# A change to a kernel

A Trainium2 kernel in raw Bass. Each change is traced through the code before it is run; then its result is given, and at the end why.

## The inputs

The reference program's inputs, by name, type and shape:

~~~text
L0_attn_x: float32 [8, 1024, 256]
L0_attn_W1: float32 [256, 1024]
L0_attn_b1: float32 [1024]
L0_attn_W2: float32 [256, 256]
L0_attn_b2: float32 [256]
L0_attn_gamma: float32 [256]
L0_attn_beta: float32 [256]
L0_ffn_ln1_g: float32 [256]
L0_ffn_ln1_b: float32 [256]
L0_ffn_w1: float32 [1024, 256]
L0_ffn_b1: float32 [1024]
L0_ffn_ln2_g: float32 [1024]
L0_ffn_ln2_b: float32 [1024]
L0_ffn_w2: float32 [256, 1024]
L0_ffn_b2: float32 [256]
~~~

## The kernel

This version passes the check below.

~~~python
import numpy as np
import concourse.bass as bass
from concourse import mybir
from contextlib import ExitStack
F32 = mybir.dt.float32
F32R = mybir.dt.float32r
BF16 = mybir.dt.bfloat16
ALU = mybir.AluOpType
ACT = mybir.ActivationFunctionType
P = 128
NB, SEQ, D = 8, 1024, 256
HEADS, DH = 16, 16
HID = 1024
EPS = 1e-5
DC = D // P
HC = HID // P
T = SEQ // P
HPC = P // DH
HALF = 512
NH = SEQ // HALF
PAIR = 2 * P
NP = T // 2
PARTS = 2
QROWS = PARTS * DH
TERMS = PARTS * QROWS
PAIRS = HEADS // 2
PPC = PAIRS // DC
BANK_PAIR = (0, 2, 1, 3)
GROUPS = DC * NH * 2 * T
PHASE = GROUPS // DC
RUN = 2 * T
ROUND = 1.5 * 2.0 ** 23
WROTE = 16 * PARTS
K_STACKED = 16 * 6
Q_STACKED = 16 * 4
ROUNDS = GROUPS // 2
WARM = (26, 8)
TABLE = (
    "zt.0",
    "zs.0 zt.1",
    "",
    "a.0",
    "zs.1",
    "a.1",
    "zs.2 zs.3 zt.2",
    "vs.1 a.2 zt.3",
    "a.3",
    "",
    "px y.1 u.1.1 u.1.0",
    "",
    "k.1.0 q.1.0 y.0",
    "",
    "u.0.0",
    "",
    "",
    "k.1.1",
    "q.1.1",
    "",
    "u.0.1 y.2",
    "f1.0.0",
    "",
    "f1.0.1 f1.1.0 f1.1.1 f1.2.0 f1.2.1 gelu.0 y.3 ln2.0 f1.3.0",
    "f1.3.1",
    "nrm2.0",
    "f1.4.0",
    "g.0.0",
    "g.0.1 f1.4.1",
    "",
    "f1.5.0 f2.0 f1.5.1",
    "gelu.1 f1.6.0 g.1.0 gelu.2 g.1.1 ln2.1 f1.6.1",
    "nrm2.1",
    "f2.1",
    "g.2.0 f1.7.0",
    "",
    "",
    "ln1 g.2.1 f1.7.1",
    "",
    "xn.0 ln2.2 f2.2",
    "g.3.0",
    "g.3.1 nrm2.2 xt.0",
    "xn.1 f2.3",
    "",
    "g.4.0 g.4.1",
    "xt.1",
    "xn.2 f2.4 xt.2",
    "",
    "k.0.0",
    "g.5.0",
    "g.5.1 gelu.3 v.0 xn.3 v.1",
    "f2.5",
    "ln2.3",
    "xt.3 v.2",
    "nrm2.3",
    "q.0.0 g.6.0",
    "",
    "k.0.1 g.6.1",
    "q.0.1",
    "f2.6",
    "g.7.0 v.3",
    "g.7.1",
    "",
    "vs.0 f2.7",
)
def parsed(row):
    return [(n.split(".")[0], *map(int, n.split(".")[1:])) for n in row.split()]
SLOTS = [parsed(row) for row in TABLE]
assert len(SLOTS) == GROUPS
OPENING = parsed("ln1 xn.0 xn.1 xt.0 xt.1 xn.2 k.0.0 q.0.0 xt.2 xn.3 v.0 xt.3 v.1 k.0.1 q.0.1 v.2 v.3 vs.0")
CLOSING = {25: parsed("zs.0 zt.0 zt.1"), 26: parsed("a.0"), 27: parsed("zs.1"), 28: parsed("a.1")}
POST = ("zt", "zs", "a")
def is_next(s):
    return s[0] in ("ln1", "xn", "xt", "v") or s[0] in ("k", "q", "vs") and s[1] == 0
FILLERS = ("zt", "a", "u", "f1", "g", "f2", "xt", "k", "q", "v")
ORDER = [s for g in range(GROUPS) for s in SLOTS[g]]
assert sorted(OPENING) == sorted(s for s in ORDER if is_next(s))
CLOSED = [s for n in sorted(CLOSING) for s in CLOSING[n]]
def steps_of(b, n):
    for g in (2 * n, 2 * n + 1):
        for s in SLOTS[g]:
            x = b + 1 if is_next(s) else b - 1 if s[0] in POST else b
            if 0 <= x < NB:
                yield x, s
    if b == NB - 1:
        for s in CLOSING.get(n, ()):
            yield b, s
REMAINING = [s for s in ORDER if s[0] in POST and s not in CLOSED]
SEQUENCE = ([(0, s) for s in OPENING] + [xs for b in range(NB) for n in range(ROUNDS) for xs in steps_of(b, n)]
            + [(NB - 1, s) for s in REMAINING])
PIECES = [xs for xs in SEQUENCE if xs[1][0] in FILLERS]
PLACE = {xs: n for n, xs in enumerate(PIECES)}
assert len(PLACE) == len(PIECES) and len(set(SEQUENCE)) == len(SEQUENCE) == NB * len(ORDER)
OPENED = sum(s[0] in FILLERS for s in OPENING)
assert not any(s[0] in FILLERS for n in range(2) for _, s in steps_of(0, n))
def in_order(*steps):
    places = [ORDER.index((n.split(".")[0], *map(int, n.split(".")[1:]))) for n in steps]
    assert places == sorted(places), steps
assert CLOSED.index(("a", 0)) < CLOSED.index(("zs", 1)) and min(CLOSING) >= 3 * RUN // 2 + 1
assert max(g for g in range(GROUPS) if {("f2", 3), ("f1", T - 1, 1)} & set(SLOTS[g])) < 2 * min(CLOSING)
in_order("a.0", "zs.2")
in_order("a.1", "zs.3")
in_order("a.3", "y.0", "f1.1.1", "y.3")
in_order("a.3", "px", "y.1", "ln1")
in_order("px", "y.2", "f1.5.1", "ln1", "xn.0")
in_order("px", "f2.0")
for _n in ("k.1.0", "q.1.0", "k.1.1", "q.1.1", "u.0.0", "u.0.1", "u.1.0", "u.1.1"):
    in_order("a.3", _n, "f1.0.0")
for _i in range(NP):
    in_order(f"y.{_i}", f"f1.{_i}.0")
    in_order(f"nrm2.{_i}", f"g.{2 * _i}.0", f"g.{2 * _i}.1", f"f2.{2 * _i}",
             f"g.{2 * _i + 1}.0", f"g.{2 * _i + 1}.1", f"f2.{2 * _i + 1}")
for _i in range(NP):
    in_order(f"g.{_i}.1", f"xt.{_i}")
in_order("vs.1", "f1.4.0")
in_order("g.5.1", "v.0")
Y_ORDER = [s[1] for s in ORDER if s[0] == "y"]
def bank_of(x, step):
    return PLACE[x, step] % 2
def turn_of(x, step):
    return PLACE[x, step] // 2 + 1
def hybrid_block_kernel(nc, x, W1, b1, b1c, W2, b2, gamc, betc, l1gc, l1bc, w1T, fb1, l2gc, l2bc, w2T, fb2, out):
    xv = x.rearrange("b (p t) d -> b p t d", p=P)
    ov = out.rearrange("b (p t) d -> b p t d", p=P)
    kd = [nc.dram_tensor(f"k_scratch{c}", [HPC, QROWS, SEQ], F32, kind="Internal").ap() for c in range(DC)]
    qd = [nc.dram_tensor(f"q_scratch{c}", [HPC, QROWS, SEQ], F32, kind="Internal").ap() for c in range(DC)]
    ctx = ExitStack()
    with ctx:
        top = [nc.sbuf_base + (-nc.sbuf_base) % 64]
        def at(name, shape, dt, offset):
            return nc.alloc_sbuf_tensor_at(name, shape, dt, offset=offset)
        def sb(name, shape, dt):
            offset = top[0]
            size = int(np.prod(shape[1:])) * (2 if dt == BF16 else 4)
            top[0] = offset + size + (-size) % 32
            return at(name, shape, dt, offset)
        QS = sb("QS", [P, PPC, SEQ], F32R)
        ks_at = top[0]
        KS = sb("KS", [P, PAIRS, SEQ], F32R)
        V = sb("V", [P, T, HEADS // 2, 3 * DH], F32)
        uz_at = top[0]
        uz = sb("uz", [P, DC, SEQ], F32)
        attn_at = top[0]
        attn = sb("attn", [P, 3, 4, HALF], F32)
        W1h = sb("W1h", [P, DC, 4 * D], F32R)
        W1l = sb("W1l", [P, DC, 4 * D], F32R)
        Wq1 = sb("Wq1", [P, DC, HID], F32R)
        Wq2 = sb("Wq2", [P, HC, D], F32R)
        W2h = sb("W2h", [P, DC, D], F32R)
        W2l = sb("W2l", [P, DC, D], F32R)
        vraw_at = top[0]
        vraw = sb("vraw", [P, T, D], F32)
        hid45 = at("hid45", [P, 2, HID], F32, vraw_at)
        hid67 = sb("hid67", [P, 2, HID], F32)
        xh_at = top[0]
        xp = sb("xp", [P, NP, 2, DC, PAIR], F32R)
        hid03 = at("hid03", [P, 4, HID], F32, xh_at)
        hT_at = top[0]
        yT = sb("yT", [P, 2, DC, PAIR], F32R)
        hg_at = top[0]
        hgh = sb("hgh", [P, 2, HALF], F32R)
        hgl = sb("hgl", [P, 2, HALF], F32R)
        part_at = top[0]
        part = sb("part", [P, T, D], F32)
        xin_at = top[0]
        xin = sb("xin", [P, T, D], F32)
        yX = at("yX", [P, NP - 2, 2, DC, PAIR], F32R, xin_at)
        fb1b = sb("fb1b", [P, HID], F32)
        kst = sb("kst", [P, PARTS, HALF], F32R)
        qst = sb("qst", [P, PARTS, HALF], F32R)
        normed = sb("normed", [P, 2, D], F32)
        tmp = sb("tmp", [P, HALF], F32)
        bvb = sb("bvb", [P, D], F32)
        cst = sb("cst", [P, D], F32)
        ident = sb("ident", [P, P], F32)
        b1s = sb("b1s", [P, 4 * DC], F32)
        gam = sb("gam", [P, DC], F32)
        bet = sb("bet", [P, DC], F32)
        l1g = sb("l1g", [P, DC], F32)
        l1b = sb("l1b", [P, DC], F32)
        l2g = sb("l2g", [P, HC], F32)
        l2b = sb("l2b", [P, HC], F32)
        epst = sb("epst", [P, 2 * T], F32)
        mhalf = sb("mhalf", [P, 2 * T], F32)
        st1 = sb("st1", [P, T, 6], F32)
        mv1 = sb("mv1", [P, T, 2], F32)
        rp1 = sb("rp1", [P, 2 * T], F32)
        rs1 = sb("rs1", [P, 2 * T], F32)
        rat = sb("rat", [P, T], F32)
        ratq = sb("ratq", [P, T], F32)
        st2 = sb("st2", [P, 2, 2, 6], F32)
        mv2 = sb("mv2", [P, 2, 2], F32)
        rp2 = sb("rp2", [P, 2], F32)
        rs2 = sb("rs2", [P, 2], F32)
        st3 = sb("st3", [P, 2, 6], F32)
        mv3 = sb("mv3", [P, T, 2], F32)
        rp3 = sb("rp3", [P, 2], F32)
        rs3 = sb("rs3", [P, T], F32)
        asum = sb("asum", [P, 2], F32)
        cm = sb("cm", [P, 2], F32)
        scl = sb("scl", [P, 2], F32)
        cq = sb("cq", [P, 2], F32)
        zX = at("zX", [P, 2, DC, PAIR], F32R, hg_at)
        w1raw = at("w1raw", [P, DC, 4 * D], F32, attn_at)
        wfraw = at("wfraw", [P, DC, HID], F32, ks_at + 4 * PPC * SEQ)
        wsraw = at("wsraw", [P, HC, D], F32, ks_at + 4 * PPC * SEQ + 4 * DC * HID)
        w2raw = at("w2raw", [P, DC * D], F32, hT_at)
        b2b = at("b2b", [P, D], F32, hT_at + 4 * DC * D)
        fb2b = at("fb2b", [P, D], F32, hT_at + 4 * (DC + 1) * D)
        bcasts = at("bcasts", [P, 2 * DC + HC, P], F32, uz_at)
        ones = at("ones", [P, P], F32, uz_at + 4 * (2 * DC + HC) * P)
        onesm = at("onesm", [P, P], F32, uz_at + 4 * (2 * DC + HC + 1) * P)
        junk = at("junk", [P, HC * D], F32, part_at)
        w2g = tmp
        SP = ctx.enter_context(nc.psum_tensor("scores", [P, 4, HALF], F32))
        OP = ctx.enter_context(nc.psum_tensor("outs", [P, 2, HALF], F32))
        FP = ctx.enter_context(nc.psum_tensor("fill", [P, 2, HALF], F32))
        def sem(name):
            return ctx.enter_context(nc.semaphore(name))
        s_w1 = sem("w1_loaded")
        s_w1s = sem("w1_split")
        s_b1 = sem("projection_biases_loaded")
        s_wf = sem("wf_loaded")
        s_ws = sem("ws_loaded")
        s_vec = sem("vectors_loaded")
        s_abs = sem("abs_summed")
        s_tot = sem("abs_total")
        s_ident = sem("identity_made")
        s_const = sem("pool_constants")
        s_ones = sem("ones_made")
        s_bc = sem("setup_operands")
        s_tern = sem("ternary_weights")
        s_cmm = sem("setup_products")
        s_setup = sem("setup_done")
        s_x = sem("x_loaded")
        s_norm = sem("normed_pair")
        s_mv1, s_rs1 = sem("input_moments"), sem("input_rstd")
        s_rat = sem("ratio_of_rstds")
        s_mv2, s_rs2 = sem("hidden_moments"), sem("hidden_rstd")
        s_mv3, s_rs3 = sem("z_moments"), sem("z_rstd")
        s_fill = [sem("filled0"), sem("filled1")]
        s_evac = [sem("evacuated0"), sem("evacuated1")]
        s_xh = sem("x_high_part")
        s_split = sem("qk_split")
        s_kw = sem("k_parts_written")
        s_qw = sem("q_parts_written")
        s_kst = [[[sem(f"k_stacked{c}_{h}_{o}") for o in range(2)] for h in range(NH)] for c in range(DC)]
        s_qst = [[sem(f"q_stacked{h}_{o}") for o in range(2)] for h in range(NH)]
        s_v = sem("v_ready")
        s_score = sem("scores_ready")
        s_silu = sem("attn_ready")
        s_av = sem("av_done")
        s_z = sem("z_ready")
        s_zs = sem("z_split")
        s_ht = sem("h_split")
        s_gelu = sem("gelu_done")
        s_hn = sem("hidden_normed")
        s_hg = sem("hidden_split")
        s_out = sem("out_written")
        block = ctx.enter_context(nc.Block())
        def wait_filled(eng, x, step):
            eng.wait_ge(s_fill[bank_of(x, step)], turn_of(x, step))
        def wait_evacuated(eng, x, step):
            eng.wait_ge(s_evac[bank_of(x, step)], turn_of(x, step))
        def y_of(i):
            return yT if i in (0, NP - 1) else yX[:, i - 1, :, :, :]
        def z_of(x, i):
            return (yT, yT, zX, yT)[i] if x == NB - 1 else (yT, zX, yT, zX)[i]
        def hid_pair(i):
            return hid03[:, 2 * i:2 * i + 2, :] if i < NP // 2 else (hid45, hid67)[i - NP // 2][:, :, :]
        def hid_of(t):
            return hid_pair(t // 2)[:, t % 2, :]
        def normed_of(x, i):
            return tmp[:, :].rearrange("p (j n) -> p j n", j=2) if (x, i) == (0, 1) else normed[:, :, :]
        def attn_of(g):
            return attn[:, 2 if g % 2 else g // 2 % 2, :, :]
        def last_opened(bank):
            return [s for s in OPENING if s[0] in FILLERS and bank_of(0, s) == bank][-1]
        @block.sync
        def _(sp):
            def load_x(b):
                for ts in (slice(0, T // 2), slice(T // 2, T)) if b == 0 else (slice(0, T),):
                    sp.dma_start(xin[:, ts, :], xv[b, :, ts, :]).then_inc(s_x, 16)
            def write_parts(x, c, h):
                if x and h == 0:
                    sp.wait_ge(s_score, 2 * GROUPS * (x - 1) + 2 * PHASE * (c + 1))
                cols = slice(h * HALF, (h + 1) * HALF)
                n = 2 * (NH * c + h)
                sp.wait_ge(s_split, 8 * x + n + 1)
                for r in range(PARTS):
                    sp.dma_start(kd[c][:, r * DH:(r + 1) * DH, cols], kst[:, r, :].bitcast(F32)).then_inc(s_kw, 16)
                sp.wait_ge(s_split, 8 * x + n + 2)
                for r in range(PARTS):
                    sp.dma_start(qd[c][:, r * DH:(r + 1) * DH, cols], qst[:, r, :].bitcast(F32)).then_inc(s_qw, 16)
            def load_k(x, c, h, o):
                sp.wait_ge(s_kw, 4 * WROTE * x + WROTE * (NH * c + h + 1))
                pairs = slice(c * PPC + o, (c + 1) * PPC, 2)
                cols = slice(h * HALF, (h + 1) * HALF)
                kv = kd[c].rearrange("(e w) r n -> e r w n", e=2)
                for e in range(2):
                    for at_row, first, rows in ((0, 0, QROWS), (QROWS, DH, DH), (QROWS + DH, 0, DH)):
                        sp.dma_start(KS[e * TERMS + at_row:e * TERMS + at_row + rows, pairs, cols].bitcast(F32),
                                     kv[e, first:first + rows, o::2, cols]).then_inc(s_kst[c][h][o], 16)
            def load_q(x, c, h, o):
                if x or c:
                    user = GROUPS * x if c else GROUPS * (x - 1) + PHASE
                    sp.wait_ge(s_score, 2 * (user + RUN * (h + 1)))
                sp.wait_ge(s_qw, 4 * WROTE * x + WROTE * (NH * c + h + 1))
                cols = slice(h * HALF, (h + 1) * HALF)
                qv = qd[c].rearrange("(e w) r n -> e r w n", e=2)
                for e in range(2):
                    for at_row in (0, QROWS):
                        sp.dma_start(QS[e * TERMS + at_row:e * TERMS + at_row + QROWS, o::2, cols].bitcast(F32),
                                     qv[e, :, o::2, cols]).then_inc(s_qst[h][o], 16)
            def store(x, i):
                wait_evacuated(sp, x, ("a", 2 * i + 1))
                ts = slice(i * T // 2, (i + 1) * T // 2)
                sp.dma_start(ov[x, :, ts, :], part[:, ts, :]).then_inc(s_out, 16)
            def body(b):
                if b:
                    for i in range(2):
                        store(b - 1, i)
                for h in range(NH):
                    write_parts(b, 1, h)
                    if b == 0 and h == 0:
                        sp.wait_ge(s_tern, 2)
                    for o in range(2):
                        load_k(b, 1, h, o)
                for h in range(NH):
                    for o in range(2):
                        load_q(b, 1, h, o)
                if b < NB - 1:
                    wait_evacuated(sp, b, ("f1", T - 3, 1))
                    load_x(b + 1)
                    for h in range(NH):
                        write_parts(b + 1, 0, h)
                        for o in range(2):
                            load_k(b + 1, 0, h, o)
                        for o in range(2):
                            load_q(b + 1, 0, h, o)
            load_x(0)
            sp.dma_start(w1raw[:, :, :], W1.rearrange("(c p) n -> p c n", p=P)).then_inc(s_w1, 16)
            sp.dma_start(b1s[:, :], b1c).then_inc(s_b1, 16)
            sp.dma_start(bvb[:, :], b1[D:2 * D].partition_broadcast(P)).then_inc(s_b1, 16)
            sp.dma_start(wfraw[:, :, :], w1T.rearrange("(c p) n -> p c n", p=P)).then_inc(s_wf, 16)
            sp.dma_start(wsraw[:, :, :], w2T.rearrange("(c p) n -> p c n", p=P)).then_inc(s_ws, 16)
            sp.dma_start(w2raw[:, :].rearrange("p (c n) -> p c n", c=DC), W2.rearrange("(c p) n -> p c n", p=P)).then_inc(s_vec, 16)
            for dst, src in ((gam, gamc), (bet, betc), (l1g, l1gc), (l1b, l1bc), (l2g, l2gc), (l2b, l2bc)):
                sp.dma_start(dst[:, :], src).then_inc(s_vec, 16)
            for dst, src in ((fb1b, fb1), (b2b, b2), (fb2b, fb2)):
                sp.dma_start(dst[:, :], src.partition_broadcast(P)).then_inc(s_vec, 16)
            for h in range(NH):
                write_parts(0, 0, h)
                for o in range(2):
                    load_k(0, 0, h, o)
                    if h or o:
                        load_q(0, 0, h, o)
            for b in range(NB):
                body(b)
            for i in range(2):
                store(NB - 1, i)
            sp.wait_ge(s_out, 32 * NB)
        @block.gpsimd
        def _(pool):
            nc.gpsimd.memset(ident[:, :], 0.0)
            nc.gpsimd.memset(epst[:, :], EPS).then_inc(s_const, 1)
            nc.gpsimd.memset(mhalf[:, :], -0.5).then_inc(s_const, 1)
            pool.drain()
            nc.gpsimd.affine_select(out=ident[:, :], in_=ident[:, :], compare_op=ALU.not_equal, fill=1.0,
                                    base=0, pattern=[[-1, P]], channel_multiplier=1).then_inc(s_ident, 1)
            nc.gpsimd.tensor_tensor(rs1[:, 0:T // 2], epst[:, 0:T // 2], mhalf[:, 0:T // 2], ALU.pow)
            def rsqrt(out_ap, in_ap, tmp_ap, n, done):
                nc.gpsimd.tensor_tensor(tmp_ap, in_ap, epst[:, 0:n], ALU.add)
                pool.drain()
                nc.gpsimd.tensor_tensor(out_ap, tmp_ap, mhalf[:, 0:n], ALU.pow).then_inc(done, 1)
            def input_rstd(b):
                for hf in range(2) if b == 0 else ():
                    ts = slice(hf * T // 2, (hf + 1) * T // 2)
                    pool.wait_ge(s_mv1, hf + 1)
                    nc.gpsimd.tensor_tensor(rp1[:, ts], mv1[:, ts, 1], epst[:, ts], ALU.add)
                    pool.drain()
                    nc.gpsimd.tensor_tensor(rs1[:, ts], rp1[:, ts], mhalf[:, ts], ALU.pow).then_inc(s_rs1, 1)
                if b:
                    pool.wait_ge(s_mv1, b + 2)
                if b:
                    nc.gpsimd.tensor_tensor(rp1[:, 0:T], mv1[:, :, 1], epst[:, 0:T], ALU.add)
                    pool.drain()
                    nc.gpsimd.tensor_tensor(rs1[:, 0:T], rp1[:, 0:T], mhalf[:, 0:T], ALU.pow).then_inc(s_rs1, 1)
                nc.gpsimd.tensor_tensor(rp1[:, T:2 * T], rp1[:, 0:T], epst[:, 0:T], ALU.mult)
                pool.drain()
                nc.gpsimd.tensor_tensor(rp1[:, T:2 * T], rp1[:, T:2 * T], mv1[:, :, 1], ALU.add)
                pool.drain()
                nc.gpsimd.tensor_tensor(rs1[:, T:2 * T], rp1[:, T:2 * T], mhalf[:, T:2 * T], ALU.pow)
                pool.drain()
                nc.gpsimd.tensor_tensor(rat[:, :], rs1[:, 0:T], rs1[:, T:2 * T], ALU.mult)
                pool.drain()
                nc.gpsimd.tensor_tensor(rat[:, :], rat[:, :], rp1[:, 0:T], ALU.mult).then_inc(s_rat, 1)
            def step(x, kind, *a):
                if kind in ("zt", "ln2", "ln1"):
                    pool.drain()
                if kind == "zt":
                    pool.wait_ge(s_mv3, NP * x + a[0] + 1)
                    rsqrt(rs3[:, 2 * a[0]:2 * a[0] + 2], mv3[:, 2 * a[0]:2 * a[0] + 2, 1], rp3[:, :], 2, s_rs3)
                elif kind == "ln2":
                    pool.wait_ge(s_mv2, NP * x + a[0] + 1)
                    rsqrt(rs2[:, :], mv2[:, :, 1], rp2[:, :], 2, s_rs2)
                elif kind == "ln1":
                    input_rstd(x)
            pool.wait_ge(s_const, 2)
            step(0, "ln1")
            nc.gpsimd.memset(V[:, :, :, :], 0.0).then_inc(s_const, 1)
            for b in range(NB):
                for n in range(ROUNDS):
                    for x, s in steps_of(b, n):
                        step(x, *s)
            for s in REMAINING:
                step(NB - 1, *s)
        @block.scalar
        def _(act):
            def silu_group(b, g):
                for hf in range(2):
                    act.wait_ge(s_score, 2 * GROUPS * b + 2 * g + hf + 1)
                    nc.scalar.activation(attn_of(g)[:, 2 * hf:2 * hf + 2, :], SP[:, 2 * hf:2 * hf + 2, :],
                                         ACT.Silu).then_inc(s_silu, 1)
            def project(x, step, out_ap, col):
                wait_filled(act, x, step)
                k = bank_of(x, step)
                nc.scalar.activation(out_ap, FP[:, k, :], ACT.Silu, bias=b1s[:, col:col + 1]).then_inc(s_evac[k], 1)
            def place_v(x, c):
                wait_evacuated(act, x, ("v", NP - 1))
                if x:
                    act.wait_ge(s_av, GROUPS * (x - 1) + PHASE * (c + 1))
                pairs = slice(c * HPC // 2, (c + 1) * HPC // 2)
                src = vraw[:, :, c * P:(c + 1) * P].rearrange("p t (j o d) -> p t j o d", o=2, d=DH)
                for o in range(2):
                    ins = nc.scalar.activation(V[:, :, pairs, 2 * o * DH:2 * o * DH + DH], src[:, :, :, o, :], ACT.Silu)
                ins.then_inc(s_v, 1)
            def step(x, kind, *a):
                me = (kind, *a)
                if kind == "xt":
                    wait_filled(act, x, me)
                    k, i = bank_of(x, me), a[0]
                    nc.scalar.activation(xp[:, i, 0, :, :],
                                         FP[:, k, :].rearrange("p (c n) -> p c n", c=DC), ACT.Copy).then_inc(s_xh, 1)
                elif kind in ("k", "q"):
                    c, h = a
                    dst, wrote = (kst, s_kw) if kind == "k" else (qst, s_qw)
                    if x or c or h:
                        act.wait_ge(wrote, WROTE * (4 * x + NH * c + h))
                    project(x, me, dst[:, 1, :].bitcast(F32), (3 if kind == "k" else 2) * DC + c)
                elif kind == "u":
                    c, h = a
                    project(x, me, uz[:, c, h * HALF:(h + 1) * HALF], c)
                elif kind == "vs":
                    place_v(x, a[0])
                elif kind == "gelu":
                    i = a[0]
                    wait_evacuated(act, x, ("f1", 2 * i + 1, 1))
                    rows = hid_pair(i)
                    nc.scalar.activation(rows, rows, ACT.Gelu).then_inc(s_gelu, 1)
            def body(b):
                for n in range(ROUNDS):
                    for g in (2 * n, 2 * n + 1):
                        silu_group(b, g)
                    for x, s in steps_of(b, n):
                        step(x, *s)
            def sum_of_abs(i):
                w, loaded = ((wfraw, s_wf), (wsraw, s_ws))[i]
                act.wait_ge(loaded, 16)
                if i:
                    act.wait_ge(s_abs, i)
                nc.scalar.activation(junk[:, :], w[:, :, :].rearrange("p c n -> p (c n)"), ACT.Abs,
                                     accum_out=asum[:, i:i + 1]).then_inc(s_abs, 1)
            def load_first_q():
                act.wait_ge(s_qw, WROTE)
                qv = qd[0].rearrange("(e w) r n -> e r w n", e=2)
                for e in range(2):
                    for at_row in (0, QROWS):
                        act.dma_start(QS[e * TERMS + at_row:e * TERMS + at_row + QROWS, 0::2, 0:HALF].bitcast(F32),
                                      qv[e, :, 0::2, 0:HALF]).then_inc(s_qst[0][0], 16)
            nc.scalar.preload_act_table(ACT.Silu)
            act.wait_ge(s_b1, 32)
            for s in OPENING:
                if s[0] == "vs":
                    act.wait_ge(s_const, 3)
                step(0, *s)
                if s == ("xt", NP - 1):
                    load_first_q()
                if s in (("v", 1), ("q", 0, 1)):
                    sum_of_abs(int(s[0] == "q"))
            for b in range(NB):
                body(b)
        @block.vector
        def _(dve):
            V_ = nc.vector
            def split_w1(part, half):
                cols = slice(half * 2 * D, (half + 1) * 2 * D)
                if part == 0:
                    dve.wait_ge(s_w1, 16)
                    V_.tensor_copy(W1h[:, :, cols], w1raw[:, :, cols])
                else:
                    dve.drain()
                    V_.tensor_tensor(W1l[:, :, cols], w1raw[:, :, cols], W1h[:, :, cols].bitcast(F32),
                                     ALU.subtract).then_inc(s_w1s, 1)
            def setup_broadcasts():
                V_.memset(onesm[:, :], 1.0 / D)
                dve.wait_ge(s_vec, 16 * 10)
                for c in range(DC):
                    cols = slice(c * D, (c + 1) * D)
                    V_.tensor_scalar(w2g[:, cols], w2raw[:, cols], gam[:, c:c + 1], None, ALU.mult)
                dve.wait_ge(s_ones, 1)
                for n in range(2 * DC + HC):
                    v = (bet[:, n:n + 1] if n < DC else l2b[:, n - DC:n - DC + 1] if n < DC + HC
                         else l1b[:, n - DC - HC:n - DC - HC + 1])
                    ins = V_.tensor_scalar(bcasts[:, n, :], ones[:, :], v, None, ALU.mult)
                ins.then_inc(s_bc, 1)
            def setup_scales():
                dve.wait_ge(s_tot, 1)
                V_.tensor_scalar(cm[:, :], OP[:, 1, 0:2], 1.0 / (D * HID), 1e-5, ALU.mult, ALU.max)
                dve.drain()
                V_.reciprocal(scl[:, :], cm[:, :])
                dve.drain()
                V_.reciprocal(cq[:, :], scl[:, :])
            def setup_ternary(raw, q, scale):
                dve.drain()
                V_.tensor_scalar(raw[:, :, :], raw[:, :, :], scale, 1.0, ALU.mult, ALU.min)
                dve.drain()
                V_.tensor_scalar(raw[:, :, :], raw[:, :, :], -1.0, ROUND, ALU.max, ALU.add)
                dve.drain()
                V_.tensor_scalar(q[:, :, :], raw[:, :, :], ROUND, None, ALU.subtract).then_inc(s_tern, 1)
            def setup_w2():
                dve.wait_ge(s_cmm, 1)
                for c in range(DC):
                    cols = slice(c * D, (c + 1) * D)
                    V_.tensor_tensor(w2g[:, cols], w2g[:, cols], FP[:, 0, 0:D], ALU.subtract)
                V_.tensor_tensor(cst[:, :], FP[:, 0, D:2 * D], b2b[:, :], ALU.add).then_inc(s_setup, 1)
                dve.drain()
                centred = w2g[:, :].rearrange("p (c n) -> p c n", c=DC)
                V_.tensor_copy(W2h[:, :, :], centred)
                dve.drain()
                V_.tensor_tensor(W2l[:, :, :], centred, W2h[:, :, :].bitcast(F32), ALU.subtract)
            def setup_hidden():
                dve.drain()
                dve.wait_ge(s_cmm, 2)
                V_.scalar_tensor_tensor(out=junk[:, 0:D], in0=FP[:, 1, 0:D], scalar=cq[:, 1:2], in1=fb2b[:, :],
                                        op0=ALU.mult, op1=ALU.add).then_inc(s_setup, 1)
                dve.drain()
                V_.tensor_tensor(cst[:, :], cst[:, :], junk[:, 0:D], ALU.add)
            def setup_input():
                for h in range(2):
                    cols = slice(h * HALF, (h + 1) * HALF)
                    dve.wait_ge(s_cmm, 3 + h)
                    V_.scalar_tensor_tensor(out=fb1b[:, cols], in0=FP[:, h, :], scalar=cq[:, 0:1], in1=fb1b[:, cols],
                                            op0=ALU.mult, op1=ALU.add).then_inc(s_setup, 1)
            def stats(rows, st, mv, done):
                for j, views in enumerate(rows):
                    for n, v in enumerate(views):
                        V_.bn_stats(st[:, j, n, :] if len(views) > 1 else st[:, j, :], v)
                dve.drain()
                for j, views in enumerate(rows):
                    src = st[:, j, :, :].rearrange("p a b -> p (a b)") if len(views) > 1 else st[:, j, :]
                    ins = V_.bn_aggr(mv[:, j, :], src)
                ins.then_inc(done, 1)
            def norm_pair(x, i):
                if i and (x, i) != (0, 1):
                    wait_filled(dve, x, ("xt", i - 1))
                for j in range(2):
                    t = 2 * i + j
                    ins = V_.tensor_scalar(normed_of(x, i)[:, j, :], xin[:, t, :], mv1[:, t, 0:1], rs1[:, t:t + 1],
                                           ALU.subtract, ALU.mult)
                ins.then_inc(s_norm, 1)
            def output(b, o):
                c, h = o // NH, o % NH
                dve.wait_ge(s_av, GROUPS * b + RUN * (o + 1))
                wait_evacuated(dve, b, ("u", c, h))
                z = uz[:, c, h * HALF:(h + 1) * HALF]
                V_.scalar_tensor_tensor(out=z, in0=OP[:, o % 2, :], scalar=1.0 / SEQ, in1=z,
                                        op0=ALU.mult, op1=ALU.mult).then_inc(s_z, 1)
            def step(x, kind, *a):
                dve.drain()
                me = (kind, *a)
                k = bank_of(x, me) if kind in FILLERS else None
                if kind == "zt":
                    i = a[0]
                    wait_filled(dve, x, me)
                    for j in range(2):
                        ins = V_.bn_stats(st3[:, j, :], FP[:, k, j * D:(j + 1) * D])
                    ins.then_inc(s_evac[k], 1)
                    dve.drain()
                    for j in range(2):
                        ins = V_.bn_aggr(mv3[:, 2 * i + j, :], st3[:, j, :])
                    ins.then_inc(s_mv3, 1)
                elif kind == "zs":
                    i = a[0]
                    z = uz[:, :, i * PAIR:(i + 1) * PAIR]
                    V_.tensor_copy(z_of(x, i)[:, 0, :, :], z)
                    dve.drain()
                    V_.tensor_tensor(z_of(x, i)[:, 1, :, :], z, z_of(x, i)[:, 0, :, :].bitcast(F32), ALU.subtract).then_inc(s_zs, 1)
                elif kind == "a":
                    i = a[0]
                    wait_filled(dve, x, me)
                    dve.wait_ge(s_rs3, NP * x + i + 1)
                    for j in range(2):
                        t = 2 * i + j
                        ins = V_.scalar_tensor_tensor(out=part[:, t, :], in0=FP[:, k, j * D:(j + 1) * D],
                                                      scalar=rs3[:, t:t + 1], in1=part[:, t, :],
                                                      op0=ALU.mult, op1=ALU.add)
                    ins.then_inc(s_evac[k], 1)
                elif kind == "px":
                    if x:
                        dve.wait_ge(s_out, 32 * x)
                    V_.tensor_tensor(part[:, :, :], xin[:, :, :],
                                     cst[:, :].unsqueeze(1).broadcast_to([P, T, D]), ALU.add)
                elif kind == "y":
                    i = a[0]
                    if i == 0:
                        dve.wait_ge(s_rat, x + 1)
                        V_.tensor_scalar(ratq[:, :], rat[:, :], cq[:, 0:1], None, ALU.mult)
                    y = tmp[:, :].rearrange("p (c n) -> p c n", c=DC)
                    V_.tensor_tensor(y, xp[:, i, 0, :, :].bitcast(F32), xp[:, i, 1, :, :].bitcast(F32), ALU.add)
                    dve.drain()
                    for c in range(DC):
                        V_.tensor_scalar(y[:, c, :], y[:, c, :], l1g[:, c:c + 1], None, ALU.mult)
                    dve.drain()
                    V_.tensor_copy(y_of(i)[:, 0, :, :], y)
                    dve.drain()
                    V_.tensor_tensor(y_of(i)[:, 1, :, :], y, y_of(i)[:, 0, :, :].bitcast(F32),
                                     ALU.subtract).then_inc(s_ht, 1)
                elif kind == "f1":
                    t, hf = a
                    if me == ("f1", T // 2, 0):
                        dve.wait_ge(s_v, 2 * x + 2)
                    wait_filled(dve, x, me)
                    cols = slice(hf * HALF, (hf + 1) * HALF)
                    V_.scalar_tensor_tensor(out=hid_of(t)[:, cols], in0=FP[:, k, :], scalar=ratq[:, t:t + 1],
                                            in1=fb1b[:, cols], op0=ALU.mult, op1=ALU.add).then_inc(s_evac[k], 1)
                elif kind == "ln2":
                    i = a[0]
                    dve.wait_ge(s_gelu, NP * x + i + 1)
                    stats([[hid_of(2 * i + j)[:, n * HALF:(n + 1) * HALF] for n in range(2)] for j in range(2)],
                          st2, mv2, s_mv2)
                elif kind == "nrm2":
                    i = a[0]
                    dve.wait_ge(s_rs2, NP * x + i + 1)
                    for j in range(2):
                        row = hid_of(2 * i + j)
                        ins = V_.tensor_scalar(row, row, mv2[:, j, 0:1], rs2[:, j:j + 1], ALU.subtract, ALU.mult)
                    ins.then_inc(s_hn, 1)
                elif kind == "g":
                    t, r = a
                    wait_filled(dve, x, me)
                    V_.tensor_tensor(tmp[:, :].rearrange("p (c n) -> p c n", n=P),
                                     FP[:, k, :].rearrange("p (c n) -> p c n", n=P),
                                     l2g[:, 4 * r:4 * r + 4].unsqueeze(2).broadcast_to([P, 4, P]),
                                     ALU.mult).then_inc(s_evac[k], 1)
                    dve.drain()
                    V_.tensor_copy(hgh[:, r, :], tmp[:, :])
                    dve.drain()
                    V_.tensor_tensor(hgl[:, r, :], tmp[:, :], hgh[:, r, :].bitcast(F32), ALU.subtract).then_inc(s_hg, 1)
                elif kind == "f2":
                    t = a[0]
                    wait_filled(dve, x, me)
                    V_.scalar_tensor_tensor(out=part[:, t, :], in0=FP[:, k, 0:D], scalar=cq[:, 1:2],
                                            in1=part[:, t, :], op0=ALU.mult, op1=ALU.add).then_inc(s_evac[k], 1)
                elif kind == "ln1":
                    if x == 0:
                        for hf in range(2):
                            dve.wait_ge(s_x, 16 * (hf + 1))
                            ts = range(hf * T // 2, (hf + 1) * T // 2)
                            stats([[xin[:, t, :]] for t in ts], st1[:, ts[0]:, :], mv1[:, ts[0]:, :], s_mv1)
                        return
                    dve.wait_ge(s_x, 16 * (x + 2))
                    stats([[xin[:, t, :]] for t in range(T)], st1, mv1, s_mv1)
                elif kind == "xn":
                    i = a[0]
                    if i == 0:
                        dve.wait_ge(s_rs1, x + 2 if x else 1)
                    elif i == NP // 2 and x == 0:
                        dve.wait_ge(s_rs1, 2)
                    norm_pair(x, i)
                elif kind == "xt":
                    i = a[0]
                    dve.wait_ge(s_xh, NP * x + i + 1)
                    V_.tensor_tensor(xp[:, i, 1, :, :], FP[:, k, :].rearrange("p (c n) -> p c n", c=DC),
                                     xp[:, i, 0, :, :].bitcast(F32), ALU.subtract).then_inc(s_evac[k], 1)
                elif kind in ("k", "q"):
                    c, h = a
                    dst = kst if kind == "k" else qst
                    wait_evacuated(dve, x, me)
                    V_.tensor_copy(dst[:, 0, :], dst[:, 1, :].bitcast(F32))
                    dve.drain()
                    V_.tensor_tensor(dst[:, 1, :], dst[:, 1, :].bitcast(F32), dst[:, 0, :].bitcast(F32),
                                     ALU.subtract).then_inc(s_split, 1)
                elif kind == "v":
                    i = a[0]
                    wait_filled(dve, x, me)
                    if i == 0 and x:
                        dve.wait_ge(s_v, 2 * x)
                    V_.tensor_tensor(vraw[:, 2 * i:2 * i + 2, :], FP[:, k, :].rearrange("p (t n) -> p t n", t=2),
                                     bvb[:, :].unsqueeze(1).broadcast_to([P, 2, D]), ALU.add).then_inc(s_evac[k], 1)
            def setup_step(g):
                if g == 0:
                    dve.drain()
                    setup_scales()
                    setup_broadcasts()
                    setup_ternary(wsraw, Wq2, scl[:, 1:2])
                elif g == 3:
                    setup_w2()
                    setup_ternary(wfraw, Wq1, scl[:, 0:1])
                elif g == 5:
                    setup_hidden()
                    setup_input()
            def body(b):
                for n in range(ROUNDS):
                    if n == 0 and b:
                        output(b - 1, DC * NH - 1)
                    elif n and 2 * n % RUN == 0:
                        output(b, 2 * n // RUN - 1)
                    if b == 0:
                        for g in (2 * n, 2 * n + 1):
                            setup_step(g)
                    for x, s in steps_of(b, n):
                        step(x, *s)
            V_.memset(ones[:, :], 1.0).then_inc(s_ones, 1)
            dve.wait_ge(s_b1, 32)
            for s in OPENING:
                step(0, *s)
                if s == ("xn", 1):
                    split_w1(0, 1)
                elif s == ("xt", 1):
                    split_w1(1, 1)
                elif s == ("xn", 2):
                    split_w1(0, 0)
                elif s == ("q", 0, 0):
                    split_w1(1, 0)
            for b in range(NB):
                body(b)
            output(NB - 1, DC * NH - 1)
            for s in REMAINING:
                step(NB - 1, *s)
        @block.tensor
        def _(pe):
            mm = nc.tensor.matmul
            def where(g):
                return g // PHASE, g // RUN % NH, g // T % 2, g % T
            def scores(b, g):
                c, h, o, t = where(g)
                if g % PHASE < RUN and t % 4 == 0:
                    pe.wait_ge(s_kst[c][t // 4][o], K_STACKED * (b + 1))
                if t == 0:
                    pe.wait_ge(s_qst[h][o], Q_STACKED * (DC * b + c + 1))
                for j in range(4):
                    if j % 2 == 0 and (b or g):
                        pe.wait_ge(s_silu, 2 * GROUPS * b + 2 * g + j // 2 - 1)
                    rows = slice(j % 2 * TERMS, (j % 2 + 1) * TERMS)
                    pair = c * PPC + j // 2 * 2 + o
                    ins = mm(SP[:, j, :], KS[rows, pair, t * P:(t + 1) * P], QS[rows, pair - c * PPC, h * HALF:(h + 1) * HALF],
                             start=True, stop=True)
                    if j % 2:
                        ins.then_inc(s_score, 1)
            def times_v(b, g, last=False):
                c, h, o, t = where(g)
                if g % PHASE == 0:
                    pe.wait_ge(s_v, 2 * b + c + 1)
                if g % RUN == 0 and (b or g >= 2 * RUN):
                    pe.wait_ge(s_z, DC * NH * b + g // RUN - 1)
                if last:
                    pe.wait_ge(s_silu, 2 * GROUPS * b + 2 * g + 2)
                for n, j in enumerate(BANK_PAIR):
                    ins = mm(OP[32 * j:32 * j + 32, g // RUN % 2, :], V[:, t, c * HPC // 2 + j, o * DH:o * DH + 2 * DH],
                             attn_of(g)[:, n, :], start=(o == 0 and t == 0), stop=(o == 1 and t == T - 1))
                ins.then_inc(s_av, 1)
            def warm_up(count):
                for _ in range(count):
                    mm(SP[:, 0, 0:P], ident[:, :], ident[:, :], start=True, stop=True)
            def step(x, kind, *a):
                me = (kind, *a)
                if kind not in FILLERS:
                    return
                k = bank_of(x, me)
                bank = FP[:, k, :]
                if 0 <= PLACE[x, me] - OPENED < 2:
                    pe.wait_ge(s_setup, 3 + k)
                if turn_of(x, me) > 1:
                    pe.wait_ge(s_evac[k], turn_of(x, me) - 1)
                passes = [(w, part, kc) for kc in range(DC) for w, part in ((W1h, 0), (W1h, 1), (W1l, 0))]
                if kind == "xt":
                    i = a[0]
                    pe.wait_ge(s_norm, NP * x + i + 1)
                    for c in range(DC):
                        for j in range(2):
                            ins = nc.tensor.transpose(bank[:, c * PAIR + j * P:c * PAIR + (j + 1) * P],
                                                      normed_of(x, i)[:, j, c * P:(c + 1) * P], ident[:, :])
                elif kind in ("k", "q", "u"):
                    c, h = a
                    if me == ("k", 0, h):
                        wait_evacuated(pe, x, ("xt", 2 * h + 1))
                    col = {"u": 0, "q": 2 * D, "k": 3 * D}[kind] + c * P
                    for n, (w, part, kc) in enumerate(passes):
                        ins = mm(bank.rearrange("p (i n) -> p i n", i=2), w[:, kc, col:col + P],
                                 xp[:, 2 * h:2 * h + 2, part, kc, :], start=n == 0, stop=n == len(passes) - 1)
                elif kind == "v":
                    i = a[0]
                    if PLACE[x, me] < PLACE[x, ("k", 0, i // 2)]:
                        wait_evacuated(pe, x, ("xt", i))
                    for j in range(2):
                        for n, (w, part, kc) in enumerate(passes):
                            ins = mm(bank[:, j * D:(j + 1) * D], xp[:, i, part, kc, j * P:(j + 1) * P],
                                     w[:, kc, D:2 * D], start=n == 0, stop=n == len(passes) - 1)
                elif kind == "f1":
                    t, hf = a
                    if t % 2 == 0 and hf == 0:
                        pe.wait_ge(s_ht, NP * x + Y_ORDER.index(t // 2) + 1)
                    passes = [(part, kc) for kc in range(DC) for part in range(2)]
                    for n, (part, kc) in enumerate(passes):
                        ins = mm(bank, y_of(t // 2)[:, part, kc, t % 2 * P:(t % 2 + 1) * P], Wq1[:, kc, hf * HALF:(hf + 1) * HALF],
                                 start=n == 0, stop=n == len(passes) - 1)
                elif kind == "g":
                    t, r = a
                    if t % 2 == 0 and r == 0:
                        pe.wait_ge(s_hn, NP * x + t // 2 + 1)
                    for n in range(4):
                        col = (4 * r + n) * P
                        ins = nc.tensor.transpose(bank[:, n * P:(n + 1) * P], hid_of(t)[:, col:col + P], ident[:, :])
                elif kind == "f2":
                    t = a[0]
                    passes = [(w, r, n) for r in range(2) for n in range(4) for w in (hgh, hgl)]
                    for i, (w, r, n) in enumerate(passes):
                        if i % 8 == 0:
                            pe.wait_ge(s_hg, 2 * T * x + 2 * t + r + 1)
                        ins = mm(bank[:, 0:D], w[:, r, n * P:(n + 1) * P], Wq2[:, 4 * r + n, :],
                                 start=i == 0, stop=i == len(passes) - 1)
                elif kind == "zt":
                    i = a[0]
                    if i % (NP // 2) == 0:
                        pe.wait_ge(s_z, DC * NH * x + (3 if i < NP // 2 else 4))
                    for j in range(2):
                        for c in range(DC):
                            toks = slice((2 * i + j) * P, (2 * i + j + 1) * P)
                            ins = nc.tensor.transpose(bank[:, j * D + c * P:j * D + (c + 1) * P], uz[:, c, toks], ident[:, :])
                elif kind == "a":
                    pe.wait_ge(s_zs, NP * x + a[0] + 1)
                    passes = [(w, part, c) for c in range(DC) for w, part in ((W2h, 0), (W2h, 1), (W2l, 0))]
                    for j in range(2):
                        for n, (w, part, c) in enumerate(passes):
                            ins = mm(bank[:, j * D:(j + 1) * D], z_of(x, a[0])[:, part, c, j * P:(j + 1) * P], w[:, c, :],
                                     start=n == 0, stop=n == len(passes) - 1)
                ins.then_inc(s_fill[k], 1)
            def setup_step(g):
                if g == 0:
                    pe.wait_ge(s_abs, 2)
                    pe.wait_ge(s_ones, 1)
                    mm(OP[:, 1, 0:2], ones[:, :], asum[:, :], start=True, stop=True).then_inc(s_tot, 1)
                elif g == 3:
                    pe.wait_ge(s_bc, 1)
                    wait_evacuated(pe, 0, last_opened(0))
                    for c in range(DC):
                        mm(FP[:, 0, 0:D], onesm[:, :], w2g[:, c * D:(c + 1) * D], start=c == 0, stop=c == DC - 1)
                    for c in range(DC):
                        ins = mm(FP[:, 0, D:2 * D], bcasts[:, c, :], w2raw[:, c * D:(c + 1) * D], start=c == 0, stop=c == DC - 1)
                    ins.then_inc(s_cmm, 1)
                elif g == 5:
                    pe.wait_ge(s_tern, 1)
                    wait_evacuated(pe, 0, last_opened(1))
                    for c in range(HC):
                        ins = mm(FP[:, 1, 0:D], bcasts[:, DC + c, :], Wq2[:, c, :].bitcast(F32), start=c == 0, stop=c == HC - 1)
                    ins.then_inc(s_cmm, 1)
                    pe.wait_ge(s_tern, 2)
                    for h in range(2):
                        pe.wait_ge(s_setup, 1 + h)
                        for c in range(DC):
                            ins = mm(FP[:, h, :], bcasts[:, DC + HC + c, :], Wq1[:, c, h * HALF:(h + 1) * HALF].bitcast(F32),
                                     start=c == 0, stop=c == DC - 1)
                        ins.then_inc(s_cmm, 1)
            def body(b):
                for n in range(ROUNDS):
                    scores(b, 2 * n)
                    for g in (2 * n - 2, 2 * n - 1):
                        if n:
                            times_v(b, g)
                        elif b:
                            times_v(b - 1, GROUPS + g)
                    scores(b, 2 * n + 1)
                    if b == 0:
                        for g in (2 * n, 2 * n + 1):
                            setup_step(g)
                    for x, s in steps_of(b, n):
                        step(x, *s)
            pe.wait_ge(s_ident, 1)
            warm_up(WARM[0])
            for s in OPENING:
                if s == ("k", 0, 0):
                    warm_up(WARM[1])
                    pe.wait_ge(s_w1s, 1)
                elif s == ("v", 0):
                    pe.wait_ge(s_w1s, 2)
                step(0, *s)
            for b in range(NB):
                body(b)
            for g in (GROUPS - 2, GROUPS - 1):
                times_v(NB - 1, g, last=True)
            for s in REMAINING:
                step(NB - 1, *s)
def kernel(L0_attn_x, L0_attn_W1, L0_attn_b1, L0_attn_W2, L0_attn_b2, L0_attn_gamma, L0_attn_beta,
           L0_ffn_ln1_g, L0_ffn_ln1_b, L0_ffn_w1, L0_ffn_b1, L0_ffn_ln2_g, L0_ffn_ln2_b, L0_ffn_w2, L0_ffn_b2):
    import numpy as _np
    import concourse.bacc as _bacc
    from concourse import mybir as _mybir
    from concourse.bass_utils import run_bass_kernel_spmd as _run
    def columns(v):
        return _np.ascontiguousarray(_np.asarray(v).reshape(-1, P).T)
    arrays = {
        "x": _np.ascontiguousarray(L0_attn_x),
        "W1": _np.ascontiguousarray(L0_attn_W1),
        "b1": _np.ascontiguousarray(L0_attn_b1),
        "b1c": columns(L0_attn_b1),
        "W2": _np.ascontiguousarray(L0_attn_W2),
        "b2": _np.ascontiguousarray(L0_attn_b2),
        "gamc": columns(L0_attn_gamma),
        "betc": columns(L0_attn_beta),
        "l1gc": columns(L0_ffn_ln1_g),
        "l1bc": columns(L0_ffn_ln1_b),
        "w1T": _np.ascontiguousarray(_np.asarray(L0_ffn_w1).T),
        "fb1": _np.ascontiguousarray(L0_ffn_b1),
        "l2gc": columns(L0_ffn_ln2_g),
        "l2bc": columns(L0_ffn_ln2_b),
        "w2T": _np.ascontiguousarray(_np.asarray(L0_ffn_w2).T),
        "fb2": _np.ascontiguousarray(L0_ffn_b2),
    }
    nc = _bacc.Bacc("TRN2", target_bir_lowering=False, num_devices=1)
    args = [nc.dram_tensor(f"in_{n}", a.shape, _mybir.dt.from_np(a.dtype), kind="ExternalInput").ap()
            for n, a in arrays.items()]
    out = nc.dram_tensor("out_dram", (NB, SEQ, D), _mybir.dt.float32, kind="ExternalOutput").ap()
    hybrid_block_kernel(nc, *args, out)
    r = _run(nc, [{f"in_{n}": a for n, a in arrays.items()}], core_ids=[0])
    return r.results[0]["out_dram"]
~~~

## The check

Each version is built for the chip and then run in the instruction-level simulator with its race detector on. The run must end, and the outputs must be finite and agree with the reference within bounds. A version can fail by a data race, a semaphore race, a deadlock, NaN or inf, wrong values, a read of memory that it has not written, or a refusal by the build. The simulator fills memory that was never written with NaN and refuses most reads of bytes that still belong to an earlier tile. The race detector takes semaphore waits and drains, with what follows from them, as order. Queue order serves between TensorE's matmuls and transposes, except in the row-tile case below; on another engine it does not order a compute instruction's write after an earlier compute instruction's read, whatever the distance. It also counts as data races, when nothing orders them, two engines on one PSUM bank and 32-partition quadrant, reads included; two matmuls from different row tiles of one tiling mode into one bank and quadrant; and two Pool instructions in which different Q7 cores both read or both write the same 16 partitions, the cores being counted from each operand's start partition. A wait on an engine's compute instruction covers its earlier compute instructions. Most reads of SBUF or PSUM bytes last written under another tensor's name are refused, padding included.

## Change 1, to the kernel above

~~~diff
--- before.py
+++ after.py
@@ -271,6 +271,7 @@
         s_cmm = sem("setup_products")
         s_setup = sem("setup_done")
         s_x = sem("x_loaded")
+        s_xh0 = sem("first_half_of_first_x_loaded")
         s_norm = sem("normed_pair")
         s_mv1, s_rs1 = sem("input_moments"), sem("input_rstd")
         s_rat = sem("ratio_of_rstds")
@@ -318,7 +319,7 @@
         def _(sp):
             def load_x(b):
                 for ts in (slice(0, T // 2), slice(T // 2, T)) if b == 0 else (slice(0, T),):
-                    sp.dma_start(xin[:, ts, :], xv[b, :, ts, :]).then_inc(s_x, 16)
+                    sp.dma_start(xin[:, ts, :], xv[b, :, ts, :]).then_inc(s_x if ts.stop == T else s_xh0, 16)
             def write_parts(x, c, h):
                 if x and h == 0:
                     sp.wait_ge(s_score, 2 * GROUPS * (x - 1) + 2 * PHASE * (c + 1))
@@ -444,9 +445,9 @@
                     rsqrt(rs2[:, :], mv2[:, :, 1], rp2[:, :], 2, s_rs2)
                 elif kind == "ln1":
                     input_rstd(x)
-            pool.wait_ge(s_const, 2)
+            nc.gpsimd.memset(V[:, :, :, :], 0.0).then_inc(s_const, 1)
+            pool.wait_ge(s_const, 3)
             step(0, "ln1")
-            nc.gpsimd.memset(V[:, :, :, :], 0.0).then_inc(s_const, 1)
             for b in range(NB):
                 for n in range(ROUNDS):
                     for x, s in steps_of(b, n):
@@ -522,7 +523,7 @@
                 if s[0] == "vs":
                     act.wait_ge(s_const, 3)
                 step(0, *s)
-                if s == ("xt", NP - 1):
+                if s == ("xt", NP // 2):
                     load_first_q()
                 if s in (("v", 1), ("q", 0, 1)):
                     sum_of_abs(int(s[0] == "q"))
@@ -703,11 +704,11 @@
                 elif kind == "ln1":
                     if x == 0:
                         for hf in range(2):
-                            dve.wait_ge(s_x, 16 * (hf + 1))
+                            dve.wait_ge(s_x if hf else s_xh0, 16)
                             ts = range(hf * T // 2, (hf + 1) * T // 2)
                             stats([[xin[:, t, :]] for t in ts], st1[:, ts[0]:, :], mv1[:, ts[0]:, :], s_mv1)
                         return
-                    dve.wait_ge(s_x, 16 * (x + 2))
+                    dve.wait_ge(s_x, 16 * (x + 1))
                     stats([[xin[:, t, :]] for t in range(T)], st1, mv1, s_mv1)
                 elif kind == "xn":
                     i = a[0]
@@ -760,8 +761,9 @@
                     for x, s in steps_of(b, n):
                         step(x, *s)
             V_.memset(ones[:, :], 1.0).then_inc(s_ones, 1)
-            dve.wait_ge(s_b1, 32)
             for s in OPENING:
+                if s == ("v", 0):
+                    dve.wait_ge(s_b1, 32)
                 step(0, *s)
                 if s == ("xn", 1):
                     split_w1(0, 1)
~~~

### Trace

1. The hunks, in order.
 - A semaphore `s_xh0` is added.
 - `load_x` signals `s_xh0` for the first half of batch 0. It signals `s_x` for the second half and for every later batch.
 - Pool's memset of `V` moves ahead of `step(0, "ln1")`, and the wait on `s_const` goes from 2 to 3.
 - ACT's `load_first_q()` moves from after `("xt", 3)` to after `("xt", 2)`. It touches `qd[0]`, `QS`, `s_qw` and `s_qst[0][0]`.
 - DVE's `ln1` waits become `s_xh0` 16, `s_x` 16, and `s_x` 16*(x+1) for x>0.
 - DVE's `wait_ge(s_b1, 32)` moves from the head of its stream to just before `("v", 0)`.

2. Names and `s_xh0`. The Python name differs from `s_xh`, and the string "first_half_of_first_x_loaded" is new. The kernel holds fewer semaphores than the 256 on the core, of which some are reserved. With T=8, the slices for b=0 are (0,4) and (4,8). `ts.stop == T` is false for the first and true for the second. For b≥1 the slice is (0,8), so it signals `s_x`. `s_xh0` therefore gets exactly one DMA of 16.

3. Counts on `s_x`. After the second half it is 16, after `load_x(1)` it is 32, and after `load_x(7)` it is 128. DVE waits 16 for hf=1, then 16*(x+1): 32 for x=1, 80 for x=4, 128 for x=7. Each equals the full sum of all loads up to that batch.
 Could a later load's increments meet an earlier wait? `load_x(b + 1)` is issued after `wait_evacuated(sp, b, ("f1", T - 3, 1))`. That evacuation is a DVE instruction issued after ln1 of batch b. So two `s_x` loads are never in flight with a wait between them. At the start, both halves are in flight together but on separate semaphores. This follows the Trainium skill's DMA page, which warns that a shared semaphore can be filled by a later DMA's early engines. Closed.

4. Reads of `xin` at the start. hf=0 reads rows 0..3, which the first DMA writes. hf=1 reads rows 4..7 after `s_x` 16. `norm_pair(0, 0)` and `(0, 1)` read rows 0..3, pairs 2 and 3 read rows 4..7, and all come after both waits on DVE. The 16 is the full increment, so the data has landed.

5. Did the early `s_b1` wait protect another DVE access? Before `("v", 0)`, DVE executes ln1, xn.0, xn.1, split, xt.0, xt.1, split, xn.2, split, k.0.0, q.0.0, split, xt.2, xn.3.
 - These read `xin` (its own waits), `w1raw` (`s_w1` 16 in `split_w1(0, 1)`, ahead of all other splits), `W1h`, `st1`, `mv1`, `rs1`, `xp`, `FP`, `kst` and `qst`.
 - None reads `bvb` or `b1s`. `bvb` is first read in `v`, and `if s == ("v", 0)` does occur in OPENING, before `step(0, *s)`.
 - `b1s` is read only on ACT, which keeps its own `act.wait_ge(s_b1, 32)` ahead of its steps.
 - Both DMAs on `s_b1` add 16, so 32 means both have landed. Nothing else increments it.
 - `fb1b`, `gam` and the other vectors are covered by `s_vec` 160 in `setup_broadcasts`.
 Closed.

6. Pool's stream is now: memset ident, epst (+1), mhalf (+1), drain, affine_select, warm pow into `rs1[:, 0:4]`, memset `V` (+1), wait `s_const` ≥3, drain (in `step`), `input_rstd(0)`.
 - The warm pow reads epst and mhalf after the first drain.
 - Does the later pow into `rs1[:, 0:4]` race the warm pow? The wait of 3 is met by the `V` memset, which covers the earlier Pool instructions, and a drain follows. Ordered.
 - Other users of `s_const`: ACT waits 3 before `vs`, the total count, and all increments come from Pool. No ambiguity.
 - Pool waits only on itself there, so it cannot deadlock. The memset delays `s_rs1`, which is timing only.

7. Is `V`'s storage shared? V takes 8*8*48*4 = 12288 bytes from its own `sb` slot. `wfraw` and `wsraw` start at `ks_at` + 16384 and use 8192 + 8192, ending exactly at the end of KS (32768). `w1raw` sits on `attn`. Nothing overlays `V`, so the earlier memset disturbs nobody. ACT's first write of V is behind `s_const` 3, and PE's reads are behind `s_v`.

8. Could ACT's earlier `load_first_q` hang? ACT now blocks on `s_qw` ≥32 before xt.3. SP's path: its initial loads need no wait, `write_parts(0, 0, 0)` waits `s_split` 1, writes k, then waits `s_split` 2 and writes q twice (16+16 = 32 = WROTE). The `s_split` increments come from DVE's k.0.0 and q.0.0.
 - Those need ACT's k.0.0 and q.0.0 projections. OPENING places them before xt.2 on ACT.
 - PE must fill them. Places are xt.0=0, xt.1=1, k.0.0=2, q.0.0=3, xt.2=4. k.0.0 needs evac0 ≥1 and q.0.0 needs evac1 ≥1, from the DVE halves of xt.0 and xt.1. `s_w1s` 1 comes from `split_w1(1, 1)` after xt.1.
 - ACT's xt.2 needs the fill at place 4, bank 0, turn 3, so evac0 ≥2, which is ACT's own k.0.0.
 - DVE's xn.2 needs the xt.1 fill and `s_rs1` 2 from Pool. Pool needs only DVE's moments.
 No link passes through ACT after xt.2. The wait ends.

9. Is the `s_qw` wait exact? The next q writes belong to `write_parts(0, 0, 1)` and need `s_split` 4, hence ACT's q.0.1, which ACT issues after this wait. So only the first two DMAs can meet 32. They write `qd[0]` columns 0:512 and the ACT loads read exactly those columns.

10. `QS` and `s_qst[0][0]`. Four DMAs of 16 give 64 = Q_STACKED. In the opening SP skips h=0, o=0, and its o=1 load targets odd slots. SP's next increment of this semaphore is `load_q(0, 1, 0, 0)`, behind `s_score` 32, and PE's first scores waited for 64. No earlier data lives in QS and nothing aliases it. HWDGE from ACT is legal, and the access patterns are unchanged.

11. Effects of ACT's pause. PE's v.0 and xt.3 use fills 5 and 6, whose banks are freed by q.0.0 (ACT, done) and by DVE's xt.2. DVE's xt.2 needs `s_xh` 3, which ACT has already issued. DVE's xt.3 waits for ACT's `s_xh` 4, which follows the pause. `sum_of_abs(0)` still follows v.1. Everything resumes once `s_qw` arrives.

12. Weighing. No fault was found in any hunk. The riskiest new access is DVE's `bvb` read with the relocated `s_b1` wait, closed by `if s == ("v", 0): dve.wait_ge(s_b1, 32)`. Next is the earlier ACT wait, closed by q.0.0 preceding xt.2 on PE, ACT and DVE. The forecast is a pass.

Verdict before the run: it passes the check (chance of passing: 93 in 100).

### Result

The version passed the check.

## Why change 1 passed

A near version failed with a semaphore race:

~~~text
SemaphoreRace: DVE (I-4174) waits for semaphore $115 x_loaded >= 16, which can be met by SP (I-120) (incremented it to 16) and also by SP (I-121) (incremented it to 32): on hardware the wait may pass after either.
~~~

From that version to this one:

~~~diff
--- before.py
+++ after.py
@@ -272,4 +272,5 @@
         s_setup = sem("setup_done")
         s_x = sem("x_loaded")
+        s_xh0 = sem("first_half_of_first_x_loaded")
         s_norm = sem("normed_pair")
         s_mv1, s_rs1 = sem("input_moments"), sem("input_rstd")
@@ -319,5 +320,5 @@
             def load_x(b):
                 for ts in (slice(0, T // 2), slice(T // 2, T)) if b == 0 else (slice(0, T),):
-                    sp.dma_start(xin[:, ts, :], xv[b, :, ts, :]).then_inc(s_x, 16)
+                    sp.dma_start(xin[:, ts, :], xv[b, :, ts, :]).then_inc(s_x if ts.stop == T else s_xh0, 16)
             def write_parts(x, c, h):
                 if x and h == 0:
@@ -704,9 +705,9 @@
                     if x == 0:
                         for hf in range(2):
-                            dve.wait_ge(s_x, 16 * (hf + 1))
+                            dve.wait_ge(s_x if hf else s_xh0, 16)
                             ts = range(hf * T // 2, (hf + 1) * T // 2)
                             stats([[xin[:, t, :]] for t in ts], st1[:, ts[0]:, :], mv1[:, ts[0]:, :], s_mv1)
                         return
-                    dve.wait_ge(s_x, 16 * (x + 2))
+                    dve.wait_ge(s_x, 16 * (x + 1))
                     stats([[xin[:, t, :]] for t in range(T)], st1, mv1, s_mv1)
                 elif kind == "xn":
~~~

The weak spot is the first two loads of `xin`. Both are issued back to back for batch 0, and DVE starts statistics on rows 0..3 while rows 4..7 may still be landing.

In the near version both loads add 16 to `s_x`, and DVE waits for 16. The message says I-120 can meet that wait by bringing it to 16, and I-121 by bringing it to 32. The Trainium skill's DMA page gives the same rule: the engines finish independently, so two loads in flight on one semaphore can fill a wait before the first has fully landed.

Here `.then_inc(s_x if ts.stop == T else s_xh0, 16)` gives the first half its own semaphore. The waits become 16 on each, then `16 * (x + 1)`. Later loads follow `wait_evacuated(sp, b, ("f1", T - 3, 1))`, which DVE reaches only after its earlier `s_x` wait.

The kernel before the change also shared `s_x`. There `dve.wait_ge(s_b1, 32)` stood ahead of ln1, and SP issues those loads after both halves of `x`. Likely that wait ordered both loads before the `s_x` wait. Change 1 moves it to `("v", 0)`, so the split semaphore replaces it. Restoring the early wait to the near version was not run.

On a chip. No chip run of this version is shown, and a pass in the simulator leaves that open.

The trace in hindsight. The forecast was right. Steps 2 and 3 decided it: one 16 on `s_xh0`, then 16, 32, 80 and 128 on `s_x`, all of which recount. Step 5 cleared the moved `s_b1` wait only through readers of `bvb` and `b1s`; it did not name the order that this wait had likely given the two `xin` loads, though step 3 covers the new order. Step 12 ranked the `bvb` read as riskiest, while the near version's run points to the first-half load. The pass settles in the simulator the earlier `load_first_q()` of steps 8 to 11.

To carry over. When a wait on a later DMA's semaphore is moved or removed, check which earlier loads it also ordered. If two of them share a semaphore, a wait asks for only the first's 16, no earlier wait orders either load before it, and the second's increments are ordered neither after that wait nor after the first's, that wait can be met by either load; one cure is to give the first its own semaphore, with every later threshold recounted.
